# A change to a kernel

A Trainium2 kernel in raw Bass. Each change is traced through the code before it is run; then its result is given, and at the end why.

## The inputs

From the reference program:

~~~python
kernel_name = 'mk_adaln_ffn_d1_seqx_r4_ea4fd5'
_drawn_inputs = setup_inputs
def setup_inputs(seed: int=0):
    np.random.seed(seed)
    _w = jnp.asarray
    def _rec_inputs():
        import jax
        import jax.numpy as jnp
        _rk = jax.random.key(seed)
        x = -0.000125 + 0.9999 * jax.random.normal(jax.random.fold_in(_rk, 1), (32, 64, 1024), jnp.float32)
        _lenS = 64 - jax.random.randint(jax.random.fold_in(_rk, 7), (32,), 0, max(1, 64 // 4) + 1, jnp.int32)
        _lenS2 = 64 - jax.random.randint(jax.random.fold_in(_rk, 8), (32,), 0, max(1, 64 // 4) + 1, jnp.int32)
        itok_B_0_7 = jax.random.randint(jax.random.fold_in(_rk, 11), (32,), 0, 8, jnp.int32)
        return (x, itok_B_0_7)
    x, itok_B_0_7 = _rec_inputs()
    def _L0_cond_setup():
        import jax, jax.numpy as jnp
        import numpy as np
        TOP_K = 2
        LANG_BIAS = 5.0
        SCALING = 32.0 / 16.0
        LANGUAGE_PAD_ID = -1
        key = jax.random.key(seed)
        ks = jax.random.split(key, 6)
        B, T, D, O, E, R = (4, 512, 1024, 1024, 8, 16)
        x = jax.random.normal(ks[0], (B, T, D), dtype=jnp.float32)
        language_ids = jax.random.randint(ks[1], (B,), 0, E).astype(jnp.int64)
        W = jax.random.normal(ks[2], (O, D), dtype=jnp.float32) * (1.0 / np.sqrt(D))
        Wr = jax.random.normal(ks[3], (E, D), dtype=jnp.float32) * (1.0 / np.sqrt(D))
        A = jax.random.normal(ks[4], (E, R, D), dtype=jnp.float32) * (1.0 / np.sqrt(D))
        Bm = jax.random.normal(ks[5], (O, R), dtype=jnp.float32) * 0.0
        Bm = jnp.broadcast_to(Bm, (E, O, R)) + jax.random.normal(ks[5], (E, O, R), dtype=jnp.float32) * 0.02
        return {'x': x, 'language_ids': language_ids, 'W': W, 'Wr': Wr, 'A': A, 'B': Bm}
    _L0_cond_all = _L0_cond_setup()
    _L0_cond_in = {k: v for k, v in _L0_cond_all.items() if k in ('W', 'Wr', 'A', 'B')}
    del _L0_cond_all
    def _L0_ffn_setup():
        import jax, jax.numpy as jnp
        import numpy as np
        OUT, IN, RANK = (1024, 1024, 256)
        B, T = (4, 1024)
        key = jax.random.key(seed)
        kx, ku, ks, kv = jax.random.split(key, 4)
        x = jax.random.normal(kx, (B, T, IN), dtype=jnp.float32)
        U = jax.random.normal(ku, (OUT, RANK), dtype=jnp.float32) / np.sqrt(OUT)
        S = jax.random.uniform(ks, (RANK,), dtype=jnp.float32, minval=0.1, maxval=10.0)
        S = jnp.sort(S)[::-1]
        V = jax.random.normal(kv, (IN, RANK), dtype=jnp.float32) / np.sqrt(IN)
        return {'x': x, 'U': U, 'S': S, 'V': V}
    _L0_ffn_all = _L0_ffn_setup()
    _L0_ffn_in = {k: v for k, v in _L0_ffn_all.items() if k in ('U', 'S', 'V')}
    del _L0_ffn_all
    return {'x': x, 'itok_B_0_7': itok_B_0_7, 'L0_cond_W': _L0_cond_in['W'], 'L0_cond_Wr': _L0_cond_in['Wr'], 'L0_cond_A': _L0_cond_in['A'], 'L0_cond_B': _L0_cond_in['B'], 'L0_ffn_U': _L0_ffn_in['U'], 'L0_ffn_S': _L0_ffn_in['S'], 'L0_ffn_V': _L0_ffn_in['V']}
def setup_inputs(seed=0):
    import zlib
    import numpy as np
    out = dict(_drawn_inputs(seed))
    spreads = {}
    factors = {'L0_cond_Wr': 4.052}
    for name, (base, spread) in spreads.items():
        noise = np.random.default_rng([zlib.crc32(name.encode()), seed]).standard_normal(out[name].shape)
        drawn = base * np.exp(spread * noise) if base else spread * noise
        out[name] = jnp.asarray(drawn.astype(out[name].dtype))
    for name, factor in factors.items():
        out[name] = (out[name] * factor).astype(out[name].dtype)
    return out
~~~

## The kernel

This version passes the check below. Parts that the changes do not touch are left out, as marked.

~~~python
from contextlib import ExitStack
import concourse.bass as bass
from concourse import mybir
F32 = mybir.dt.float32
F32R = mybir.dt.float32r
I32 = mybir.dt.int32
U32 = mybir.dt.uint32
ALU = mybir.AluOpType
ACT = mybir.ActivationFunctionType
LANG_BIAS = 5.0
SCALING = 32.0 / 16.0
def adaln_ffn(nc, xt, x, ids, VW, W, AW, B, U, S, out):
    P = 128
    TILES, _, DC, _ = xt.shape
    D = DC * P
    E = 8
    ER = AW.shape[2] - E
    R = ER // E
    OC, _, HQ = W.shape
    O = OC * P
    RANK = U.shape[1] * P
    MC = RANK // P
    BANK = 512
    HALF = D // BANK
    CPB = BANK // P
    LOG = ER
    Z0 = ER + E
    COLS = ER + E + RANK
    TCOLS = ER + E + P
    MH = HQ // P
    WRING = 4
    XTR = 4
    XR = 6
    GATE_STEPS = 7
    FINS = 4
# ... lines 36 to 38 left out
    with ExitStack() as ctx:
        def sb(name, shape, dt):
            return ctx.enter_context(nc.sbuf_tensor(name, shape, dt))
        def bank(name):
            return ctx.enter_context(nc.psum_tensor(name, [P, BANK], F32))
        def sem(name):
            return ctx.enter_context(nc.semaphore(name))
        x_all = sb("x_all", [P, XR, D], F32)
        xt_raw = sb("xt_raw", [P, XTR, DC, P], F32)
        xT_hi = sb("xT_hi", [P, XTR, DC, P], F32R)
        xT_lo = sb("xT_lo", [P, XTR, DC, P], F32R)
# ... lines 50 to 63 left out
        bv_hi = sb("bv_hi", [P, RANK], F32R)
        bv_lo = sb("bv_lo", [P, RANK], F32R)
        ident = sb("ident", [P, P], F32)
# ... lines 67 to 81 left out
        gh = sb("gh", [P, 2, ER], F32)
        ghT_hi = sb("ghT_hi", [P, 2 * P], F32R)
        ghT_lo = sb("ghT_lo", [P, 2 * P], F32R)
        z_sb = sb("z_sb", [P, 2, P], F32)
        zs = sb("zs", [P, 5, P], F32)
        zh = w_hi[:, :, :].rearrange("p c n -> p (c n)")[:, 0:2 * 7 * P].rearrange("p (q j n) -> p q j n", q=2, j=7)
        zl = w_lo[:, :, :].rearrange("p c n -> p (c n)")[:, 0:2 * 7 * P].rearrange("p (q j n) -> p q j n", q=2, j=7)
        w_flat = w_raw[:, :, :].rearrange("p c n -> p (c n)")
        b_raw = w_flat[:, 0:OC * ER].rearrange("p (c n) -> p c n", c=OC)
        u_raw = w_flat[:, OC * ER:OC * ER + MC * O].rearrange("p (m o) -> p m o", m=MC)
        y = vw_raw[:, :, :].rearrange("p c n -> p (c n)")[:, 0:MC * O].rearrange("p (m o) -> p m o", m=MC)
        tsum = vw_raw[:, :, :].rearrange("p c n -> p (c n)")[:, MC * O:2 * MC * O].rearrange("p (j n) -> p j n", n=BANK)
        ups = vw_raw[:, :, :].rearrange("p c n -> p (c n)")[:, 2 * MC * O:2 * MC * O + 3 * BANK].rearrange(
# ... lines 95 to 97 left out
        pj = [bank("pj0"), bank("pj1")]
        fin = [bank(f"fin{n}") for n in range(FINS)]
        gt = bank("gt")
        zt = bank("zt")
        gt_both = gt[:, 0:2 * P]
        bv_ps = gt[:, RANK:2 * RANK]
        zt_v = zt[:, :].rearrange("p (m t n) -> p m t n", m=MC, t=2)
        vw_load = [sem(f"vw_load{k}") for k in range(OC)]
        vw_rest_load = sem("vw_rest_load")
        w_load = [sem(f"w_load{k}") for k in range(OC)]
# ... lines 108 to 135 left out
        bv_lo_done = sem("bv_lo_done")
        xt_hi = sem("xt_hi")
        xt_lo = sem("xt_lo")
# ... lines 139 to 142 left out
        exp_done = sem("exp_done")
        gh_done = sem("gh_done")
        gt_done = sem("gt_done")
        gt_hi = sem("gt_hi")
        gt_lo = sem("gt_lo")
        z_copied = sem("z_copied")
        zt_done = sem("zt_done")
        x22_copied = sem("x22_copied")
        sums_done = sem("sums_done")
        za_hi = sem("za_hi")
        za_lo = sem("za_lo")
        zb_hi = sem("zb_hi")
        zb_lo = sem("zb_lo")
# ... lines 156 to 165 left out
        LAST = TILES - 1
        PAIRS = TILES // 2
        LAG = 4
        PRODS = 7
        READS = 6
        ADDS = 3
        bank_a, bank_b, bank_c, bank_d = fin
        def w_chunk(i):
            return vw_raw[:, i // 2, RANK:RANK + HQ] if i % 2 == 0 else w_raw[:, i // 2, :]
        block = ctx.enter_context(nc.Block())
        @block.sync
        def _(sp):
            def load_w(k):
                sp.dma_start(w_raw[:, k, :], W[k, :, :]).then_inc(w_load[k], 16)
            def load_xt(t):
                if t >= XTR:
                    sp.wait_ge(xt_lo, t - XTR + 1)
                sp.dma_start(xt_raw[:, t % XTR, :, :], xt[t, :, :, :]).then_inc(xt_load[t % XTR], 16)
            def load_x(t):
                if t >= XR:
                    sp.wait_ge(stored[t % XR], 16 * (t // XR))
                sp.dma_start(x_all[:, t % XR, :], x_v[t, :, :]).then_inc(x_load[t % XR], 16)
            def store_pair(p):
                sp.wait_ge(fin_read, READS * p + 6)
                sp.dma_start(out_v[2 * p, :, :], x_all[:, (2 * p) % XR, :]).then_inc(stored[(2 * p) % XR], 16)
                sp.wait_ge(side_add, ADDS * p + 3)
                sp.dma_start(out_v[2 * p + 1, :, :], x_all[:, (2 * p + 1) % XR, :]).then_inc(stored[(2 * p + 1) % XR], 16)
# ... lines 193 to 208 left out
            for t in range(1, XTR):
                load_xt(t)
            sp.dma_start(s_col[:, :], S).then_inc(s_load, 16)
            sp.wait_ge(w_lo_done, 12)
            sp.dma_start(u_raw, U).then_inc(u_load, 16)
            load_xt(XTR)
            for t in range(LAG):
                load_x(t)
            load_xt(XTR + 1)
            for t in range(LAG, XR):
                load_x(t)
            for p in range(1, PAIRS):
                if 2 * p + XTR < TILES:
                    load_xt(2 * p + XTR)
                    load_xt(2 * p + 1 + XTR)
                if 2 * p >= XR:
                    load_x(2 * p)
                    load_x(2 * p + 1)
                if p >= 2:
                    store_pair(p - 2)
            p = PAIRS - 2
            sp.wait_ge(fin_read, READS * p + 4)
            sp.dma_start(out_v[2 * p, :, 0:BANK], x_all[:, (2 * p) % XR, 0:BANK]).then_inc(stored[(2 * p) % XR], 16)
            sp.wait_ge(fin_read, READS * p + 5)
            sp.wait_ge(side_add, ADDS * p + 3)
            sp.dma_start(out_v[2 * p + 1, :, :], x_all[:, (2 * p + 1) % XR, :]).then_inc(stored[(2 * p + 1) % XR], 16)
            sp.wait_ge(fin_read, READS * p + 6)
            sp.dma_start(out_v[2 * p, :, BANK:D], x_all[:, (2 * p) % XR, BANK:D]).then_inc(stored[(2 * p) % XR], 16)
            for n in range(5):
                t, lo, hi = ((LAST - 1, 0, BANK), (LAST - 1, BANK, D), (LAST, 0, BANK),
# ... lines 239 to 245 left out
        def _(pool):
            nc.gpsimd.memset(zeros[:, :].bitcast(F32), 0.0).then_inc(const, 1)
            nc.gpsimd.memset(ident[:, :], 0.0).then_inc(const, 1)
            pool.wait_ge(const, 2)
            nc.gpsimd.affine_select(out=ident[:, :], in_=ident[:, :], compare_op=ALU.not_equal, fill=1.0,
                                    base=0, pattern=[[-1, P]], channel_multiplier=1).then_inc(const, 1)
            for e in range(E):
                nc.gpsimd.memset(iota_e[:, e:e + 1], float(e)).then_inc(const, 1)
            def split_x(t):
                pool.wait_ge(xt_hi, t + 1)
                nc.gpsimd.tensor_sub(xT_lo[:, t % XTR, :, :], xt_raw[:, t % XTR, :, :],
                                     xT_hi[:, t % XTR, :, :].bitcast(F32)).then_inc(xt_lo, 1)
            def make_tsum(j):
                if j == 1:
                    pool.wait_ge(tsum_done, 1)
                if j == 3:
                    pool.wait_ge(tsum_done, 2)
                a, b = ((y[:, 0, BANK:], y[:, 0, 0:BANK]), (y[:, 1, BANK:], tsum[:, 0, :]),
                        (y[:, 1, BANK:], y[:, 0, BANK:]), (y[:, 1, 0:BANK], tsum[:, 1, :]))[j]
                nc.gpsimd.tensor_sub(tsum[:, j, :], a, b).then_inc(tsum_done, 1)
            def side(t, n, j):
                cols = slice(n * BANK, (n + 1) * BANK)
                pool.wait_ge(x_load[t % XR], 16 * (t // XR + 1))
                nc.gpsimd.tensor_add(x_all[:, t % XR, cols], x_all[:, t % XR, cols], ups[:, j, :]).then_inc(side_add, 1)
            def sides(p):
                pool.wait_ge(fin_read, READS * p + 1)
                side(2 * p + 1, 0, 1)
                side(2 * p, 1, 1)
                pool.wait_ge(fin_read, READS * p + 3)
                side(2 * p + 1, 1, 2)
            split_x(0)
            pool.wait_ge(w_lo_done, 2 * OC)
            split_x(1)
            split_x(2)
            split_x(3)
            pool.wait_ge(y_done, MC)
            make_tsum(0)
            make_tsum(1)
            pool.wait_ge(gh_done, 2)
            make_tsum(2)
            make_tsum(3)
# ... lines 287 to 300 left out
        def _(pe):
            def triple(dst, l_hi, l_lo, r_hi, r_lo, first, last, shared=False):
                nc.tensor.matmul(dst, l_hi, r_hi, start=first, stop=False, skip_group_check=shared)
                nc.tensor.matmul(dst, l_hi, r_lo, start=False, stop=False, skip_group_check=shared)
                return nc.tensor.matmul(dst, l_lo, r_hi, start=False, stop=last, skip_group_check=shared)
            def p_dst(h, m):
                j = MH * h + m
                return fin[j // 2][:, RANK * (j % 2):RANK * (j % 2 + 1)]
# ... lines 309 to 330 left out
            def p_chunk(i):
# ... lines 332 to 335 left out
                for m in range(MH):
# ... lines 337 to 339 left out
                    if k == OC - 1 and m % 2 == 1:
                        last.then_inc(p_ready, 1)
                if k < OC - 1:
                    last.then_inc(w_used, 1)
            def project(t):
                q, r = t % 2, t % XTR
                pe.wait_ge(xt_lo, t + 1)
                if t >= 2:
                    pe.wait_ge(gh_done, t - 1)
                    pe.wait_ge(z_copied, t - 1)
                for k in range(DC):
                    if t == 0 and k == 0:
                        pe.wait_ge(aw_lo, 1)
                    if t == 0 and k % 2 == 0:
                        pe.wait_ge(p_lo, k // 2 + 1)
                    last = triple(pj[q][:, 0:TCOLS], xT_hi[:, r, k, :], xT_lo[:, r, k, :],
                                  proj_hi[:, k, 0:TCOLS], proj_lo[:, k, 0:TCOLS], k == 0, k == DC - 1)
                    if t >= 2 and t % 2 == 0 and k == MH:
                        mix(t // 2 - 1)
                last.then_inc(pj_done, 1)
            def half_t(p):
                r = (2 * p) % XTR
                dst = zt_v[:, 1, :, :]
                for k in range(DC):
                    last = triple(dst, proj_hi[:, k, TCOLS:COLS], proj_lo[:, k, TCOLS:COLS],
                                  xT_hi[:, r:r + 2, k, :], xT_lo[:, r:r + 2, k, :], k == 0, False, shared=True)
                    if k == MH + 1:
                        pe.wait_ge(z_copied, 2 * p + 2)
                        for t in range(2):
                            nc.tensor.matmul(zt_v[:, 0, t, :], z_sb[:, t, :], ident[:, :], start=False, stop=False,
                                             is_transpose=True, skip_group_check=True)
                last.then_inc(xt_used, 1)
            def zt_free(p):
                pe.wait_ge(za_lo, p)
                pe.wait_ge(sums_done, 4 * p)
            def transpose_gh(p):
                pe.wait_ge(gh_done, 2 * p + 2)
                if p >= 1:
                    pe.wait_ge(gt_lo, p)
                for t in range(2):
                    last = nc.tensor.transpose(gt[:, t * P:(t + 1) * P], gh[:, t, :], ident[:, :])
                last.then_inc(gt_done, 1)
            def mix(p):
                if p == 0:
                    pe.wait_ge(bv_lo_done, 1)
                pe.wait_ge(gt_lo, p + 1)
                for m in range(MC):
                    cols = slice(m * P, (m + 1) * P)
                    last = triple(zt[:, 2 * m * P:2 * (m + 1) * P], bv_hi[:, cols], bv_lo[:, cols],
                                  ghT_hi[:, :], ghT_lo[:, :], False, True, shared=True)
                last.then_inc(zt_done, 1)
            def product(p, dst, x, y_hi, y_lo, first, last):
                q = p % 2
                triple(dst[:, :], zh[:, q, x, :], zl[:, q, x, :], y_hi, y_lo, first, last, shared=True).then_inc(prod, 1)
            def us(m, n):
                cols = slice(n * BANK, (n + 1) * BANK)
                return us_hi[:, m, cols], us_lo[:, m, cols]
            def t_of(j):
                return th[:, j, :], tl[:, j, :]
            def free_bank(p, read_count):
                if p >= 1:
                    pe.wait_ge(fin_read, READS * (p - 1) + read_count)
            def p1(p):
                pe.wait_ge(za_lo, p + 1)
                if p == 0:
                    pe.wait_ge(us_lo_done, 1)
                free_bank(p, 4)
                product(p, bank_a, 0, *us(0, 0), True, False)
            def p6(p):
                pe.wait_ge(zb_lo, p + 1)
                if p == 0:
                    pe.wait_ge(tl_done, 1)
                free_bank(p, 1)
                product(p, bank_b, 4, *t_of(1), True, True)
            def p7(p):
# ... lines 415 to 418 left out
            def p5(p):
                free_bank(p, 6)
                product(p, bank_d, 3, *t_of(0), True, False)
            def p2(p):
                if p == 0:
                    pe.wait_ge(us_lo_done, MC)
                pe.wait_ge(u_copied, p + 1)
                product(p, bank_a, 1, *us(1, 0), False, True)
            def p4(p):
                pe.wait_ge(fin_read, READS * p + 2)
                product(p, bank_c, 2, *t_of(3), False, True)
            def p3(p):
                pe.wait_ge(fin_read, READS * p + 3)
                product(p, bank_d, 6, *us(1, 1), False, True)
# ... lines 433 to 438 left out
            def second_part(p):
                p4(p)
                p3(p)
            def expand(q, dst, x, lo, hi):
                for m in range(MC):
                    last = triple(dst[:, 0:hi - lo], zh[:, q, x + m, :], zl[:, q, x + m, :],
                                  us_hi[:, m, lo:hi], us_lo[:, m, lo:hi], m == 0, m == MC - 1)
                last.then_inc(end_prod, 1)
# ... lines 447 to 466 left out
            for p in range(1, PAIRS):
# ... lines 468 to 472 left out
                    second_part(p - 2)
                zt_free(p)
                half_t(p)
                transpose_gh(p)
            p = PAIRS - 2
            q = (PAIRS - 1) % 2
            p1(p)
# ... lines 480 to 482 left out
            p5(p)
            p2(p)
            second_part(p)
            pe.wait_ge(za_lo, PAIRS)
            expand(q, bank_b, 0, 0, BANK)
            pe.wait_ge(fin_read, READS * p + 4)
            expand(q, bank_a, 0, BANK, D)
            pe.wait_ge(zb_lo, PAIRS)
            pe.wait_ge(fin_read, READS * p + 5)
            expand(q, bank_c, MC, 0, BANK)
# ... lines 493 to 497 left out
        def _(act):
# ... lines 499 to 516 left out
            def split_x(t):
                act.wait_ge(xt_load[t % XTR], 16 * (t // XTR + 1))
                if t >= XTR:
                    act.wait_ge(xt_used, (t - XTR) // 2 + 1)
                nc.scalar.copy(xT_hi[:, t % XTR, :, :], xt_raw[:, t % XTR, :, :]).then_inc(xt_hi, 1)
            def split_us(m):
                nc.scalar.copy(us_hi[:, m, :], y[:, m, :]).then_inc(us_hi_done, 1)
            def make_y(m):
                nc.scalar.activation(y[:, m, :], u_raw[:, m, :], ACT.Copy, scale=s_col[:, m:m + 1]).then_inc(y_done, 1)
            def split_t(b):
                act.wait_ge(tsum_done, 2 * b + 2)
                nc.scalar.copy(th[:, 2 * b:2 * b + 2, :], tsum[:, 2 * b:2 * b + 2, :]).then_inc(th_done, 1)
            def zh_free(p):
                if p >= 2:
                    act.wait_ge(prod, PRODS * (p - 1))
            def split_za(p):
                act.wait_ge(zt_done, p + 1)
                zh_free(p)
                nc.scalar.copy(zh[:, p % 2, 0:MC, :], zt_v[:, :, 0, :]).then_inc(za_hi, 1)
            def split_zb_plain(p):
                act.wait_ge(za_lo, p + 1)
                nc.scalar.copy(zh[:, p % 2, MC:2 * MC, :], zt_v[:, :, 1, :]).then_inc(zb_hi, 1)
            def copy_x22(p):
                if p >= 1:
                    act.wait_ge(zb_lo, p)
                nc.scalar.copy(zs[:, 0, :], zt_v[:, 1, 1, :]).then_inc(x22_copied, 1)
            def split_zb(p):
                act.wait_ge(sums_done, 4 * p + 4)
                nc.scalar.copy(zh[:, p % 2, 2:7, :], zs[:, :, :]).then_inc(zb_hi, 1)
            def copy_u(p):
                act.wait_ge(prod, PRODS * p + 1)
                if p >= 1:
                    act.wait_ge(fin_read, READS * (p - 1) + 1)
                nc.scalar.copy(ups[:, 0, :], bank_a[:, :]).then_inc(u_copied, 1)
            def split_gh(p):
                act.wait_ge(gt_done, p + 1)
                nc.scalar.copy(ghT_hi[:, :], gt_both).then_inc(gt_hi, 1)
            def copy_z(t):
                act.wait_ge(gate_step, GATE_STEPS * t + 1)
                nc.scalar.copy(z_sb[:, t % 2, :], pj[t % 2][:, Z0:TCOLS]).then_inc(z_copied, 1)
            def exp_top(s):
                act.wait_ge(dtop_ready, s + 1)
                nc.scalar.activation(etop[:, :], dtop[:, :], ACT.Exp, accum_out=esum[:, :]).then_inc(exp_done, 1)
            def pair(p):
                if p < PAIRS - 1:
                    split_x(2 * p + 2)
                split_za(p - 1)
                copy_x22(p - 1)
                copy_u(p - 2)
                copy_z(2 * p)
                exp_top(2 * p)
                split_zb(p - 1)
                if p < PAIRS - 1:
                    split_x(2 * p + 3)
                copy_z(2 * p + 1)
                exp_top(2 * p + 1)
                split_gh(p)
            first = RANK + P
            act.dma_start(vw_raw[:, 0, first:], VW[0, :, first:]).then_inc(vw_rest_load, 16)
            act.dma_start(vw_raw[:, 1, :], VW[1, :, :]).then_inc(vw_load[1], 16)
            act.wait_ge(const, 3 + E)
            nc.scalar.activation(esum[:, :], iota_e[:, 0:1], ACT.Exp).then_inc(act_warm, 1)
            act.wait_ge(act_warm, 1)
            for i in range(2 * OC):
                if i % 2 == 0:
# ... lines 582 to 605 left out
            act.wait_ge(bv_done, 1)
            nc.scalar.activation(bv_hi[:, :], bv_ps, ACT.Copy, scale=SCALING).then_inc(bv_hi_done, 1)
            split_t(0)
            copy_z(1)
            exp_top(1)
            act.wait_ge(y_done, 2)
            split_us(1)
            split_gh(0)
            split_x(4)
            split_za(0)
            copy_x22(0)
            split_t(1)
            copy_z(2)
            exp_top(2)
            split_zb(0)
            copy_z(3)
            exp_top(3)
            split_x(5)
            split_gh(1)
            for p in range(2, PAIRS):
                pair(p)
            copy_u(PAIRS - 2)
# ... lines 628 to 630 left out
        def _(dve):
# ... lines 632 to 645 left out
            def split_us(m):
                dve.wait_ge(us_hi_done, m + 1)
                nc.vector.tensor_sub(us_lo[:, m, :], y[:, m, :], us_hi[:, m, :].bitcast(F32)).then_inc(us_lo_done, 1)
# ... lines 649 to 658 left out
            def gates_top(s):
                q = s % 2
                n = GATE_STEPS * s
                dve.wait_ge(pj_done, s + 1)
                nc.vector.scalar_tensor_tensor(logit[:, :], target[:, s, :], LANG_BIAS, pj[q][:, LOG:LOG + E],
                                               ALU.mult, ALU.add).then_inc(gate_step, 1)
                nc.vector.drain()
                nc.vector.max(top[:, :], logit[:, :]).then_inc(gate_step, 1)
                nc.vector.drain()
                nc.vector.tensor_scalar(dtop[:, :], top[:, 0:2], top[:, 0:1], None, ALU.subtract).then_inc(dtop_ready, 1)
                nc.vector.max_index(top_i[:, :], top[:, :], logit[:, :]).then_inc(gate_step, 1)
                dve.wait_ge(gate_step, n + 3)
                nc.vector.tensor_tensor(chosen[:, :, :],
                                        iota_e[:, :].rearrange("p (o e) -> p o e", o=1).to_broadcast([P, 2, E]),
                                        top_i[:, 0:2].rearrange("p (j o) -> p j o", o=1).to_broadcast([P, 2, E]),
                                        ALU.is_equal).then_inc(gate_step, 1)
            def gates_apply(s):
                q = s % 2
                n = GATE_STEPS * s
                dve.wait_ge(exp_done, s + 1)
                nc.vector.reciprocal(rsum[:, :], esum[:, :]).then_inc(gate_step, 1)
                dve.wait_ge(gate_step, n + 4)
                nc.vector.tensor_tensor(pick[:, :, :], chosen[:, :, :],
                                        etop[:, :].rearrange("p (j o) -> p j o", o=1).to_broadcast([P, 2, E]),
                                        ALU.mult).then_inc(gate_step, 1)
                dve.wait_ge(gate_step, n + 6)
                nc.vector.tensor_add(gate[:, :], pick[:, 0, :], pick[:, 1, :]).then_inc(gate_step, 1)
                dve.wait_ge(gate_step, n + 7)
                nc.vector.scalar_tensor_tensor(gh[:, q, :].rearrange("p (e r) -> p e r", e=E),
                                               pj[q][:, 0:ER].rearrange("p (e r) -> p e r", e=E), rsum[:, :],
                                               gate[:, :].rearrange("p (e o) -> p e o", o=1).to_broadcast([P, E, R]),
                                               ALU.mult, ALU.mult).then_inc(gh_done, 1)
            def split_gh(p):
                dve.wait_ge(gt_hi, p + 1)
                nc.vector.tensor_sub(ghT_lo[:, :], gt_both, ghT_hi[:, :].bitcast(F32)).then_inc(gt_lo, 1)
            def split_t(b):
                dve.wait_ge(th_done, b + 1)
                nc.vector.tensor_sub(tl[:, 2 * b:2 * b + 2, :], tsum[:, 2 * b:2 * b + 2, :],
                                     th[:, 2 * b:2 * b + 2, :].bitcast(F32)).then_inc(tl_done, 1)
            def split_za(p):
                dve.wait_ge(za_hi, p + 1)
                if p < PAIRS - 1:
                    dve.wait_ge(x22_copied, p + 1)
                nc.vector.tensor_sub(zl[:, p % 2, 0:MC, :], zt_v[:, :, 0, :],
                                     zh[:, p % 2, 0:MC, :].bitcast(F32)).then_inc(za_lo, 1)
            def split_zb_plain(p):
                dve.wait_ge(zb_hi, p + 1)
                nc.vector.tensor_sub(zl[:, p % 2, MC:2 * MC, :], zt_v[:, :, 1, :],
                                     zh[:, p % 2, MC:2 * MC, :].bitcast(F32)).then_inc(zb_lo, 1)
            def sums(p):
                n = 4 * p
                nc.vector.tensor_add(zs[:, 1, :], zt_v[:, 0, 1, :], zs[:, 0, :]).then_inc(sums_done, 1)
                dve.wait_ge(sums_done, n + 1)
                nc.vector.tensor_sub(zs[:, 2, :], zs[:, 1, :], zt_v[:, 0, 0, :]).then_inc(sums_done, 1)
                dve.wait_ge(sums_done, n + 2)
                nc.vector.tensor_sub(zs[:, 3, :], zs[:, 0, :], zs[:, 2, :]).then_inc(sums_done, 1)
                nc.vector.tensor_sub(zs[:, 4, :], zt_v[:, 1, 0, :], zs[:, 2, :]).then_inc(sums_done, 1)
            def split_zb(p):
                dve.wait_ge(zb_hi, p + 1)
                nc.vector.tensor_sub(zl[:, p % 2, 2:7, :], zs[:, :, :],
                                     zh[:, p % 2, 2:7, :].bitcast(F32)).then_inc(zb_lo, 1)
            def up(p, j):
                if j == 1:
                    dve.wait_ge(u_copied, p + 1)
                dve.wait_ge(prod, PRODS * p + j + 1)
                if p >= 1:
                    dve.wait_ge(side_add, ADDS * (p - 1) + 1 + j)
                if j == 2:
                    dve.wait_ge(fin_read, READS * p + 1)
                nc.vector.tensor_add(ups[:, j, :], (bank_b if j == 1 else bank_c)[:, :], ups[:, j - 1, :]).then_inc(fin_read, 1)
            def residual(p, src, after, t, n):
                cols = slice(n * BANK, (n + 1) * BANK)
# ... lines 731 to 733 left out
            def xb1(p):
                residual(p, bank_d, 4, 2 * p + 1, 1)
            def xa0(p):
                residual(p, bank_a, 5, 2 * p, 0)
            def xb0(p):
                dve.wait_ge(side_add, ADDS * p + 1)
                residual(p, bank_c, 6, 2 * p + 1, 0)
            def xa1(p):
                dve.wait_ge(side_add, ADDS * p + 2)
                residual(p, bank_d, 7, 2 * p, 1)
            def residual_end(n, src, t, lo, hi):
                dve.wait_ge(x_load[t % XR], 16 * (t // XR + 1))
                dve.wait_ge(end_prod, n + 1)
                nc.vector.tensor_add(x_all[:, t % XR, lo:hi], src[:, 0:hi - lo], x_all[:, t % XR, lo:hi]).then_inc(end_read, 1)
            def pair_2():
                split_zb(0)
                split_us(1)
                split_za(1)
                up(0, 1)
                up(0, 2)
                sums(1)
                gates_top(4)
                gates_apply(4)
                xb1(0)
                xa0(0)
                gates_top(5)
                gates_apply(5)
                xb0(0)
                xa1(0)
                split_gh(2)
            def pair(p):
                split_zb(p - 2)
                split_za(p - 1)
                sums(p - 1)
                gates_top(2 * p)
                gates_apply(2 * p)
                up(p - 2, 1)
                up(p - 2, 2)
                xb1(p - 2)
                xa0(p - 2)
                gates_top(2 * p + 1)
                gates_apply(2 * p + 1)
                xb0(p - 2)
                xa1(p - 2)
                if p == PAIRS - 1:
                    split_zb(p - 1)
                split_gh(p)
            dve.wait_ge(vw_load[0], 16)
            nc.vector.tensor_copy(w_hi[:, 0, 0:P], w_chunk(0)[:, 0:P]).then_inc(w_first_hi, 1)
            for i in range(2 * OC):
# ... lines 784 to 801 left out
            nc.vector.scalar_tensor_tensor(bv_lo[:, :], bv_ps, SCALING, bv_hi[:, :].bitcast(F32),
                                           ALU.mult, ALU.subtract).then_inc(bv_lo_done, 1)
            split_us(0)
            gates_top(1)
            gates_apply(1)
            split_gh(0)
            split_t(0)
            split_za(0)
            sums(0)
            gates_top(2)
            gates_apply(2)
            gates_top(3)
            gates_apply(3)
            split_t(1)
            split_gh(1)
            pair_2()
            for p in range(3, PAIRS):
                pair(p)
# ... lines 820 to 833 left out
def kernel(**inputs):
# ... lines 835 to 837 left out
    P = 128
    x = np.ascontiguousarray(inputs["x"])
    NB, SEQ, D = x.shape
    TILES, DC = NB * SEQ // P, D // P
    A, Wr, B, U, S, V = (np.asarray(inputs[n]) for n in
                         ("L0_cond_A", "L0_cond_Wr", "L0_cond_B", "L0_ffn_U", "L0_ffn_S", "L0_ffn_V"))
    E, R, _ = A.shape
    O, RANK = V.shape
    OC = O // P
    W = np.asarray(inputs["L0_cond_W"]).reshape(P, OC, D)
# ... lines 848 to 861 left out
    for name, a in laid.items():
        a = np.ascontiguousarray(a)
        arrays["in_" + name] = a
        args.append(nc.dram_tensor("in_" + name, a.shape, mybir.dt.from_np(a.dtype), kind="ExternalInput").ap())
    out = nc.dram_tensor("out", x.shape, F32, kind="ExternalOutput")
# ... lines 867 to 870 left out
~~~

## The check

Each version is built for the chip and then run in the instruction-level simulator with its race detector on. The run must end, and the outputs must be finite and agree with the reference within bounds. A version can fail by a data race, a semaphore race, a deadlock, NaN or inf, wrong values, a read of memory that it has not written, or a refusal by the build. The simulator fills memory that was never written with NaN and refuses most reads of bytes that still belong to an earlier tile.

## Change 1, to the kernel above

~~~diff
--- before.py
+++ after.py
@@ -83,11 +83,13 @@
         ghT_hi = sb("ghT_hi", [P, 2 * P], F32R)
         ghT_lo = sb("ghT_lo", [P, 2 * P], F32R)
         z_sb = sb("z_sb", [P, 2, P], F32)
-        zs = sb("zs", [P, 5, P], F32)
         zh = w_hi[:, :, :].rearrange("p c n -> p (c n)")[:, 0:2 * 7 * P].rearrange("p (q j n) -> p q j n", q=2, j=7)
         zl = w_lo[:, :, :].rearrange("p c n -> p (c n)")[:, 0:2 * 7 * P].rearrange("p (q j n) -> p q j n", q=2, j=7)
         w_flat = w_raw[:, :, :].rearrange("p c n -> p (c n)")
         b_raw = w_flat[:, 0:OC * ER].rearrange("p (c n) -> p c n", c=OC)
+        zs = w_flat[:, 0:8 * P].rearrange("p (j n) -> p j n", n=P)
+        blk = w_flat[:, 8 * P:16 * P].rearrange("p (q m n) -> p q m n", q=2, m=4)
+        tr = w_flat[:, 16 * P:24 * P].rearrange("p (q m n) -> p q m n", q=2, m=4)
         u_raw = w_flat[:, OC * ER:OC * ER + MC * O].rearrange("p (m o) -> p m o", m=MC)
         y = vw_raw[:, :, :].rearrange("p c n -> p (c n)")[:, 0:MC * O].rearrange("p (m o) -> p m o", m=MC)
         tsum = vw_raw[:, :, :].rearrange("p c n -> p (c n)")[:, MC * O:2 * MC * O].rearrange("p (j n) -> p j n", n=BANK)
@@ -99,9 +101,9 @@
         fin = [bank(f"fin{n}") for n in range(FINS)]
         gt = bank("gt")
         zt = bank("zt")
-        gt_both = gt[:, 0:2 * P]
         bv_ps = gt[:, RANK:2 * RANK]
-        zt_v = zt[:, :].rearrange("p (m t n) -> p m t n", m=MC, t=2)
+        zt_bank = [zt, gt]
+        zt_v = [b[:, :].rearrange("p (m t n) -> p m t n", m=MC, t=2) for b in zt_bank]
         vw_load = [sem(f"vw_load{k}") for k in range(OC)]
         vw_rest_load = sem("vw_rest_load")
         w_load = [sem(f"w_load{k}") for k in range(OC)]
@@ -143,11 +145,16 @@
         exp_done = sem("exp_done")
         gh_done = sem("gh_done")
         gt_done = sem("gt_done")
+        blk_done = sem("blk_done")
+        tr_load = sem("tr_load")
+        tr_diag = sem("tr_diag")
         gt_hi = sem("gt_hi")
         gt_lo = sem("gt_lo")
         z_copied = sem("z_copied")
         zt_done = sem("zt_done")
-        x22_copied = sem("x22_copied")
+        z_half_copied = sem("z_half_copied")
+        zb_copied = sem("zb_copied")
+        z0_done = sem("z0_done")
         sums_done = sem("sums_done")
         za_hi = sem("za_hi")
         za_lo = sem("za_lo")
@@ -166,6 +173,9 @@
         LAST = TILES - 1
         PAIRS = TILES // 2
         LAG = 4
+        SQ = 32
+        SQS = P // SQ
+        MOVES = 16 * SQS * (SQS - 1)
         PRODS = 7
         READS = 6
         ADDS = 3
@@ -217,6 +227,13 @@
             load_xt(XTR + 1)
             for t in range(LAG, XR):
                 load_x(t)
+            def move_blocks(p):
+                sp.wait_ge(blk_done, 3 * p)
+                for i in range(SQS):
+                    for j in range(SQS):
+                        if i != j:
+                            sp.dma_start(tr[SQ * j:SQ * (j + 1), p % 2, :, SQ * i:SQ * (i + 1)],
+                                         blk[SQ * i:SQ * (i + 1), p % 2, :, SQ * j:SQ * (j + 1)]).then_inc(tr_load, 16)
             for p in range(1, PAIRS):
                 if 2 * p + XTR < TILES:
                     load_xt(2 * p + XTR)
@@ -224,6 +241,8 @@
                 if 2 * p >= XR:
                     load_x(2 * p)
                     load_x(2 * p + 1)
+                if p < PAIRS - 1:
+                    move_blocks(p)
                 if p >= 2:
                     store_pair(p - 2)
             p = PAIRS - 2
@@ -255,6 +274,13 @@
                 pool.wait_ge(xt_hi, t + 1)
                 nc.gpsimd.tensor_sub(xT_lo[:, t % XTR, :, :], xt_raw[:, t % XTR, :, :],
                                      xT_hi[:, t % XTR, :, :].bitcast(F32)).then_inc(xt_lo, 1)
+            def split_x_half(t, h):
+                pool.wait_ge(xt_hi, t + 1)
+                ks = slice(h * MH, (h + 1) * MH)
+                op = nc.gpsimd.tensor_sub(xT_lo[:, t % XTR, ks, :], xt_raw[:, t % XTR, ks, :],
+                                          xT_hi[:, t % XTR, ks, :].bitcast(F32))
+                if h == 1:
+                    op.then_inc(xt_lo, 1)
             def make_tsum(j):
                 if j == 1:
                     pool.wait_ge(tsum_done, 1)
@@ -273,7 +299,8 @@
                 side(2 * p, 1, 1)
                 pool.wait_ge(fin_read, READS * p + 3)
                 side(2 * p + 1, 1, 2)
-            split_x(0)
+            split_x_half(0, 0)
+            split_x_half(0, 1)
             pool.wait_ge(w_lo_done, 2 * OC)
             split_x(1)
             split_x(2)
@@ -346,6 +373,7 @@
                 pe.wait_ge(xt_lo, t + 1)
                 if t >= 2:
                     pe.wait_ge(gh_done, t - 1)
+                if 2 <= t < 4:
                     pe.wait_ge(z_copied, t - 1)
                 for k in range(DC):
                     if t == 0 and k == 0:
@@ -354,30 +382,37 @@
                         pe.wait_ge(p_lo, k // 2 + 1)
                     last = triple(pj[q][:, 0:TCOLS], xT_hi[:, r, k, :], xT_lo[:, r, k, :],
                                   proj_hi[:, k, 0:TCOLS], proj_lo[:, k, 0:TCOLS], k == 0, k == DC - 1)
-                    if t >= 2 and t % 2 == 0 and k == MH:
+                    if t == 2 and k == MH:
+                        mix(0)
+                    if t >= 5 and t % 2 == 1 and k == MH:
                         mix(t // 2 - 1)
                 last.then_inc(pj_done, 1)
             def half_t(p):
                 r = (2 * p) % XTR
-                dst = zt_v[:, 1, :, :]
+                dst = zt_v[p % 2][:, 1, :, :]
                 for k in range(DC):
                     last = triple(dst, proj_hi[:, k, TCOLS:COLS], proj_lo[:, k, TCOLS:COLS],
                                   xT_hi[:, r:r + 2, k, :], xT_lo[:, r:r + 2, k, :], k == 0, False, shared=True)
-                    if k == MH + 1:
-                        pe.wait_ge(z_copied, 2 * p + 2)
+                    if k == MH + 1 and (p == 0 or p == PAIRS - 1):
+                        pe.wait_ge(z_copied, 2 if p == 0 else 4)
                         for t in range(2):
-                            nc.tensor.matmul(zt_v[:, 0, t, :], z_sb[:, t, :], ident[:, :], start=False, stop=False,
+                            nc.tensor.matmul(zt_v[p % 2][:, 0, t, :], z_sb[:, t, :], ident[:, :], start=False, stop=False,
                                              is_transpose=True, skip_group_check=True)
                 last.then_inc(xt_used, 1)
             def zt_free(p):
-                pe.wait_ge(za_lo, p)
-                pe.wait_ge(sums_done, 4 * p)
+                if p == 1:
+                    pe.wait_ge(bv_lo_done, 1)
+                if p == 2:
+                    pe.wait_ge(za_lo, 1)
+                if p >= 2:
+                    pe.wait_ge(sums_done, 4 * (p - 1))
+                if p >= 3:
+                    pe.wait_ge(z_half_copied, p - 2)
             def transpose_gh(p):
+                dst = gt if p == 0 else pj[0]
                 pe.wait_ge(gh_done, 2 * p + 2)
-                if p >= 1:
-                    pe.wait_ge(gt_lo, p)
                 for t in range(2):
-                    last = nc.tensor.transpose(gt[:, t * P:(t + 1) * P], gh[:, t, :], ident[:, :])
+                    last = nc.tensor.transpose(dst[:, t * P:(t + 1) * P], gh[:, t, :], ident[:, :])
                 last.then_inc(gt_done, 1)
             def mix(p):
                 if p == 0:
@@ -385,7 +420,7 @@
                 pe.wait_ge(gt_lo, p + 1)
                 for m in range(MC):
                     cols = slice(m * P, (m + 1) * P)
-                    last = triple(zt[:, 2 * m * P:2 * (m + 1) * P], bv_hi[:, cols], bv_lo[:, cols],
+                    last = triple(zt_bank[p % 2][:, 2 * m * P:2 * (m + 1) * P], bv_hi[:, cols], bv_lo[:, cols],
                                   ghT_hi[:, :], ghT_lo[:, :], False, True, shared=True)
                 last.then_inc(zt_done, 1)
             def product(p, dst, x, y_hi, y_lo, first, last):
@@ -400,14 +435,16 @@
                 if p >= 1:
                     pe.wait_ge(fin_read, READS * (p - 1) + read_count)
             def p1(p):
-                pe.wait_ge(za_lo, p + 1)
                 if p == 0:
+                    pe.wait_ge(za_lo, 1)
                     pe.wait_ge(us_lo_done, 1)
+                else:
+                    pe.wait_ge(zb_lo, p + 1)
                 free_bank(p, 4)
                 product(p, bank_a, 0, *us(0, 0), True, False)
             def p6(p):
-                pe.wait_ge(zb_lo, p + 1)
                 if p == 0:
+                    pe.wait_ge(zb_lo, 1)
                     pe.wait_ge(tl_done, 1)
                 free_bank(p, 1)
                 product(p, bank_b, 4, *t_of(1), True, True)
@@ -473,7 +510,7 @@
                     second_part(p - 2)
                 zt_free(p)
                 half_t(p)
-                transpose_gh(p)
+            transpose_gh(PAIRS - 1)
             p = PAIRS - 2
             q = (PAIRS - 1) % 2
             p1(p)
@@ -483,7 +520,7 @@
             p5(p)
             p2(p)
             second_part(p)
-            pe.wait_ge(za_lo, PAIRS)
+            pe.wait_ge(za_lo, 2)
             expand(q, bank_b, 0, 0, BANK)
             pe.wait_ge(fin_read, READS * p + 4)
             expand(q, bank_a, 0, BANK, D)
@@ -532,25 +569,38 @@
             def split_za(p):
                 act.wait_ge(zt_done, p + 1)
                 zh_free(p)
-                nc.scalar.copy(zh[:, p % 2, 0:MC, :], zt_v[:, :, 0, :]).then_inc(za_hi, 1)
+                nc.scalar.copy(zh[:, p % 2, 0:MC, :], zt_v[p % 2][:, :, 0, :]).then_inc(za_hi, 1)
             def split_zb_plain(p):
-                act.wait_ge(za_lo, p + 1)
-                nc.scalar.copy(zh[:, p % 2, MC:2 * MC, :], zt_v[:, :, 1, :]).then_inc(zb_hi, 1)
-            def copy_x22(p):
-                if p >= 1:
-                    act.wait_ge(zb_lo, p)
-                nc.scalar.copy(zs[:, 0, :], zt_v[:, 1, 1, :]).then_inc(x22_copied, 1)
+                act.wait_ge(za_lo, 2)
+                nc.scalar.copy(zh[:, p % 2, MC:2 * MC, :], zt_v[p % 2][:, :, 1, :]).then_inc(zb_hi, 1)
+            def copy_half(p):
+                act.wait_ge(zt_done, p + 1)
+                act.wait_ge(zb_lo, p)
+                nc.scalar.copy(zs[:, 1:3, :], zt_v[p % 2][:, 1, :, :]).then_inc(z_half_copied, 1)
             def split_zb(p):
                 act.wait_ge(sums_done, 4 * p + 4)
-                nc.scalar.copy(zh[:, p % 2, 2:7, :], zs[:, :, :]).then_inc(zb_hi, 1)
+                if p == 0:
+                    nc.scalar.copy(zh[:, 0, 2:7, :], zs[:, 2:7, :]).then_inc(zb_hi, 1)
+                else:
+                    zh_free(p)
+                    nc.scalar.copy(zh[:, p % 2, :, :], zs[:, 0:7, :]).then_inc(zb_hi, 1)
+            def split_gh_moved(p):
+                act.wait_ge(tr_load, MOVES * p)
+                act.wait_ge(tr_diag, SQS * p)
+                nc.scalar.copy(ghT_hi[:, :], tr[:, p % 2, 0:2, :]).then_inc(gt_hi, 1)
+            def move_diagonal(p):
+                act.wait_ge(blk_done, 3 * p)
+                for i in range(SQS):
+                    rows = slice(SQ * i, SQ * (i + 1))
+                    nc.scalar.copy(tr[rows, p % 2, :, rows], blk[rows, p % 2, :, rows]).then_inc(tr_diag, 1)
             def copy_u(p):
                 act.wait_ge(prod, PRODS * p + 1)
                 if p >= 1:
                     act.wait_ge(fin_read, READS * (p - 1) + 1)
                 nc.scalar.copy(ups[:, 0, :], bank_a[:, :]).then_inc(u_copied, 1)
             def split_gh(p):
-                act.wait_ge(gt_done, p + 1)
-                nc.scalar.copy(ghT_hi[:, :], gt_both).then_inc(gt_hi, 1)
+                act.wait_ge(gt_done, 1 if p == 0 else 2)
+                nc.scalar.copy(ghT_hi[:, :], (gt if p == 0 else pj[0])[:, 0:2 * P]).then_inc(gt_hi, 1)
             def copy_z(t):
                 act.wait_ge(gate_step, GATE_STEPS * t + 1)
                 nc.scalar.copy(z_sb[:, t % 2, :], pj[t % 2][:, Z0:TCOLS]).then_inc(z_copied, 1)
@@ -560,17 +610,22 @@
             def pair(p):
                 if p < PAIRS - 1:
                     split_x(2 * p + 2)
-                split_za(p - 1)
-                copy_x22(p - 1)
                 copy_u(p - 2)
-                copy_z(2 * p)
+                if p == PAIRS - 1:
+                    copy_z(2 * p)
                 exp_top(2 * p)
-                split_zb(p - 1)
                 if p < PAIRS - 1:
                     split_x(2 * p + 3)
-                copy_z(2 * p + 1)
+                split_gh_moved(p - 1)
+                copy_half(p - 1)
+                split_zb(p - 1)
+                if p == PAIRS - 1:
+                    copy_z(2 * p + 1)
                 exp_top(2 * p + 1)
-                split_gh(p)
+                if p < PAIRS - 1:
+                    move_diagonal(p)
+                else:
+                    split_gh(p)
             first = RANK + P
             act.dma_start(vw_raw[:, 0, first:], VW[0, :, first:]).then_inc(vw_rest_load, 16)
             act.dma_start(vw_raw[:, 1, :], VW[1, :, :]).then_inc(vw_load[1], 16)
@@ -613,15 +668,13 @@
             split_gh(0)
             split_x(4)
             split_za(0)
-            copy_x22(0)
+            nc.scalar.copy(zs[:, 2, :], zt_v[0][:, 1, 1, :]).then_inc(zb_copied, 1)
             split_t(1)
-            copy_z(2)
             exp_top(2)
             split_zb(0)
-            copy_z(3)
             exp_top(3)
+            move_diagonal(1)
             split_x(5)
-            split_gh(1)
             for p in range(2, PAIRS):
                 pair(p)
             copy_u(PAIRS - 2)
@@ -672,6 +725,11 @@
                                         iota_e[:, :].rearrange("p (o e) -> p o e", o=1).to_broadcast([P, 2, E]),
                                         top_i[:, 0:2].rearrange("p (j o) -> p j o", o=1).to_broadcast([P, 2, E]),
                                         ALU.is_equal).then_inc(gate_step, 1)
+            def turn_z(t):
+                nc.vector.transpose(blk[:, (t // 2) % 2, 2 + t % 2, :], pj[t % 2][:, Z0:TCOLS]).then_inc(blk_done, 1)
+            def turn_gh(p):
+                dve.wait_ge(gh_done, 2 * p + 2)
+                nc.vector.transpose(blk[:, p % 2, 0:2, :], gh[:, :, :]).then_inc(blk_done, 1)
             def gates_apply(s):
                 q = s % 2
                 n = GATE_STEPS * s
@@ -690,33 +748,52 @@
                                                ALU.mult, ALU.mult).then_inc(gh_done, 1)
             def split_gh(p):
                 dve.wait_ge(gt_hi, p + 1)
-                nc.vector.tensor_sub(ghT_lo[:, :], gt_both, ghT_hi[:, :].bitcast(F32)).then_inc(gt_lo, 1)
+                nc.vector.tensor_sub(ghT_lo[:, :], (gt if p == 0 else pj[0])[:, 0:2 * P],
+                                     ghT_hi[:, :].bitcast(F32)).then_inc(gt_lo, 1)
+            def split_gh_moved(p):
+                dve.wait_ge(gt_hi, p + 1)
+                nc.vector.tensor_sub(ghT_lo[:, :].rearrange("p (t n) -> p t n", t=2), tr[:, p % 2, 0:2, :],
+                                     ghT_hi[:, :].bitcast(F32).rearrange("p (t n) -> p t n", t=2)).then_inc(gt_lo, 1)
             def split_t(b):
                 dve.wait_ge(th_done, b + 1)
                 nc.vector.tensor_sub(tl[:, 2 * b:2 * b + 2, :], tsum[:, 2 * b:2 * b + 2, :],
                                      th[:, 2 * b:2 * b + 2, :].bitcast(F32)).then_inc(tl_done, 1)
             def split_za(p):
-                dve.wait_ge(za_hi, p + 1)
-                if p < PAIRS - 1:
-                    dve.wait_ge(x22_copied, p + 1)
-                nc.vector.tensor_sub(zl[:, p % 2, 0:MC, :], zt_v[:, :, 0, :],
+                dve.wait_ge(za_hi, 1 if p == 0 else 2)
+                if p == 0:
+                    dve.wait_ge(zb_copied, 1)
+                nc.vector.tensor_sub(zl[:, p % 2, 0:MC, :], zt_v[p % 2][:, :, 0, :],
                                      zh[:, p % 2, 0:MC, :].bitcast(F32)).then_inc(za_lo, 1)
             def split_zb_plain(p):
                 dve.wait_ge(zb_hi, p + 1)
-                nc.vector.tensor_sub(zl[:, p % 2, MC:2 * MC, :], zt_v[:, :, 1, :],
+                nc.vector.tensor_sub(zl[:, p % 2, MC:2 * MC, :], zt_v[p % 2][:, :, 1, :],
                                      zh[:, p % 2, MC:2 * MC, :].bitcast(F32)).then_inc(zb_lo, 1)
+            def sums_first():
+                nc.vector.tensor_add(zs[:, 3, :], zt_v[0][:, 0, 1, :], zs[:, 2, :]).then_inc(sums_done, 1)
+                dve.wait_ge(sums_done, 1)
+                nc.vector.tensor_sub(zs[:, 4, :], zs[:, 3, :], zt_v[0][:, 0, 0, :]).then_inc(sums_done, 1)
+                dve.wait_ge(sums_done, 2)
+                nc.vector.tensor_sub(zs[:, 5, :], zs[:, 2, :], zs[:, 4, :]).then_inc(sums_done, 1)
+                nc.vector.tensor_sub(zs[:, 6, :], zt_v[0][:, 1, 0, :], zs[:, 4, :]).then_inc(sums_done, 1)
             def sums(p):
                 n = 4 * p
-                nc.vector.tensor_add(zs[:, 1, :], zt_v[:, 0, 1, :], zs[:, 0, :]).then_inc(sums_done, 1)
+                dve.wait_ge(zt_done, p + 1)
+                dve.wait_ge(tr_load, MOVES * p)
+                dve.wait_ge(tr_diag, SQS * p)
+                dve.wait_ge(z_half_copied, p)
+                nc.vector.tensor_add(zs[:, 0:8:7, :], zt_v[p % 2][:, 0, :, :], tr[:, p % 2, 2:4, :]).then_inc(z0_done, 1)
+                dve.wait_ge(z0_done, p)
+                nc.vector.tensor_add(zs[:, 3, :], zs[:, 7, :], zs[:, 2, :]).then_inc(sums_done, 1)
                 dve.wait_ge(sums_done, n + 1)
-                nc.vector.tensor_sub(zs[:, 2, :], zs[:, 1, :], zt_v[:, 0, 0, :]).then_inc(sums_done, 1)
+                nc.vector.tensor_sub(zs[:, 4, :], zs[:, 3, :], zs[:, 0, :]).then_inc(sums_done, 1)
                 dve.wait_ge(sums_done, n + 2)
-                nc.vector.tensor_sub(zs[:, 3, :], zs[:, 0, :], zs[:, 2, :]).then_inc(sums_done, 1)
-                nc.vector.tensor_sub(zs[:, 4, :], zt_v[:, 1, 0, :], zs[:, 2, :]).then_inc(sums_done, 1)
+                nc.vector.tensor_sub(zs[:, 5, :], zs[:, 2, :], zs[:, 4, :]).then_inc(sums_done, 1)
+                nc.vector.tensor_sub(zs[:, 6, :], zs[:, 1, :], zs[:, 4, :]).then_inc(sums_done, 1)
             def split_zb(p):
                 dve.wait_ge(zb_hi, p + 1)
-                nc.vector.tensor_sub(zl[:, p % 2, 2:7, :], zs[:, :, :],
-                                     zh[:, p % 2, 2:7, :].bitcast(F32)).then_inc(zb_lo, 1)
+                first = 2 if p == 0 else 0
+                nc.vector.tensor_sub(zl[:, p % 2, first:7, :], zs[:, first:7, :],
+                                     zh[:, p % 2, first:7, :].bitcast(F32)).then_inc(zb_lo, 1)
             def up(p, j):
                 if j == 1:
                     dve.wait_ge(u_copied, p + 1)
@@ -745,39 +822,45 @@
                 dve.wait_ge(x_load[t % XR], 16 * (t // XR + 1))
                 dve.wait_ge(end_prod, n + 1)
                 nc.vector.tensor_add(x_all[:, t % XR, lo:hi], src[:, 0:hi - lo], x_all[:, t % XR, lo:hi]).then_inc(end_read, 1)
+            def gates(t):
+                gates_top(t)
+                if 2 <= t < TILES - 2:
+                    turn_z(t)
+                gates_apply(t)
             def pair_2():
                 split_zb(0)
                 split_us(1)
-                split_za(1)
                 up(0, 1)
                 up(0, 2)
+                split_gh_moved(1)
+                xb1(0)
+                gates(4)
                 sums(1)
-                gates_top(4)
-                gates_apply(4)
-                xb1(0)
+                gates(5)
+                turn_gh(2)
                 xa0(0)
-                gates_top(5)
-                gates_apply(5)
                 xb0(0)
                 xa1(0)
-                split_gh(2)
+                split_zb(1)
             def pair(p):
-                split_zb(p - 2)
-                split_za(p - 1)
-                sums(p - 1)
-                gates_top(2 * p)
-                gates_apply(2 * p)
+                gates(2 * p)
                 up(p - 2, 1)
                 up(p - 2, 2)
+                split_gh_moved(p - 1)
                 xb1(p - 2)
                 xa0(p - 2)
-                gates_top(2 * p + 1)
-                gates_apply(2 * p + 1)
-                xb0(p - 2)
-                xa1(p - 2)
-                if p == PAIRS - 1:
+                sums(p - 1)
+                gates(2 * p + 1)
+                if p < PAIRS - 1:
+                    turn_gh(p)
+                    xb0(p - 2)
+                    xa1(p - 2)
                     split_zb(p - 1)
-                split_gh(p)
+                else:
+                    split_zb(p - 1)
+                    xb0(p - 2)
+                    xa1(p - 2)
+                    split_gh(p)
             dve.wait_ge(vw_load[0], 16)
             nc.vector.tensor_copy(w_hi[:, 0, 0:P], w_chunk(0)[:, 0:P]).then_inc(w_first_hi, 1)
             for i in range(2 * OC):
@@ -807,13 +890,11 @@
             split_gh(0)
             split_t(0)
             split_za(0)
-            sums(0)
-            gates_top(2)
-            gates_apply(2)
-            gates_top(3)
-            gates_apply(3)
+            sums_first()
+            gates(2)
+            gates(3)
+            turn_gh(1)
             split_t(1)
-            split_gh(1)
             pair_2()
             for p in range(3, PAIRS):
                 pair(p)
~~~

### Trace

1. Diff in order.
 - `zs`, `blk` and `tr` become views of `w_flat`.
 - `gt_both` goes, and `zt_bank = [zt, gt]` alternates by pair.
 - Semaphores `blk_done`, `tr_load`, `tr_diag`, `z_half_copied`, `zb_copied` and `z0_done` are new; `x22_copied` goes.
 - SP gains `move_blocks(p)`, 12 DMAs for each p in 1..6.
 - Pool splits x tile 0 in halves.
 - PE moves `mix` to odd t (except `mix(0)`, still at t=2), limits z transposes to p=0 and 7, and sends the last gh transpose to `pj[0]`. `zt_free`, `p1`, `p6` and final `za_lo` waits change.
 - ACT gains `copy_half`, `split_gh_moved` and `move_diagonal`; `pair` is reordered.
 - DVE gains `turn_z`, `turn_gh` and `sums_first`; `sums`, `pair_2` and `pair` are reordered.

2. Space and aliasing. MH=4, HQ=512, OC=8, so `w_flat` has 4096 elements. `zs` is 0:1024 (over `b_raw`), `blk` 1024:2048 and `tr` 2048:3072 (over `u_raw`). Can they overwrite live data? ACT's first `zs` write follows its wait on `bv_done`; the split of B is not printed. `u_raw` is last read by `make_y`. Pool waits `y_done >= MC` before `make_tsum(0)`, DVE `split_t(0)` depends on that, and `turn_z(2)` comes later. That orders `blk` and then `tr`.

3. Layout. DVE transposes 32×32 blocks, each staying in place. The move sends `blk[32i rows, 32j cols]` to `tr[32j rows, 32i cols]` for i≠j, and ACT copies i=j: a full 128×128 transpose. DMA steps partitions in dim 0 only. ACT slices start at 0/32/64/96.

4. Counts. Each middle pair gives two `turn_z` and one `turn_gh`: `blk_done` 3p. MOVES = 16·4·3 = 192, matching 12 DMAs of 16. Can p+1's DMAs meet p's wait? They need `blk_done 3(p+1)`, hence `turn_gh(p+1)`, which follows `sums(p)` and its full `tr_load` wait. ACT's wait for p precedes `gt_hi`, which DVE awaits before that point. No early fill.

5. Reuse of `blk`/`tr`. `turn_z(2p)` overwrites the slot read by pair p-2's DMAs and diagonal copies; `sums(p-2)` waited for both. `tr` slot p%2 was read by `split_gh_moved(p-2)` on both engines and by `sums(p-2)`, all before `turn_gh(p)`.

6. PSUM banks. `half_t(1)` starts in `gt`, which held bv and the first gh transposes. `bv_lo_done` covers bv; `mix(0)` in `project(2)` waited `gt_lo 1`, covering both reads of columns 0:256. `half_t(2)` in `zt` needs `za_lo 1` and `sums_done 4`; DVE had waited `zb_copied`. For p=3 it needs `sums_done 8` and `z_half_copied 1`, exactly `sums(1)` and `copy_half(1)`. For p=7 it needs 24 and 5, which match `sums(5)` and `copy_half(5)`.

7. Written bits. With no z transposes in middle pairs, what does `mix` add to in columns 0:256? `half_t` opens with start=True. The Trainium skill's PSUM page says this clears bits over the whole bank, so the first mix matmul overwrites and the following ones accumulate. Columns 256:512 have bits set and accumulate onto `half_t`. The other parity's `half_t` is in another bank.

8. Bank collision. `copy_half(p)` on ACT and the first op of `sums(p)` on DVE read one bank. DVE waits `z_half_copied >= p` first. `turn_z` reads `pj` only for t=2..13, and ACT's `copy_z` now serves only 0, 1, 14 and 15. Both remaining `zs` extraction readers at p=0 are ordered by `zb_copied`.

9. Arithmetic. `zs[:, 0:8:7]` is rows 0 and 7, first half for t=0 and 1. Rows 1,2 are the second half for t=0,1. Row 3 = row 7 + row 2, row 4 = row 3 − row 0, row 5 = row 2 − row 4, row 6 = row 1 − row 4. These equal the old formulas, and rows 0:7 land in `zh` 0..6 in the old order. Each DVE read-after-write has `z0_done` or `sums_done` between; the final two rows reach `split_zb` through `sums_done 4p+4` and `zb_hi`.

10. `zs`, `zh` and `ghT` reuse. `copy_half(p)` waits `zb_lo p`, so both readers of pair p-1 finished. `split_zb` now calls `zh_free(p)`; `zl` follows through `zb_hi`. `split_gh_moved(p)` no longer waits on PE transposes: can `mix(p-1)` still read `ghT_hi`? ACT's `copy_half(p-1)` waited `zt_done p`, and at p=1 `split_za(0)` waited `zt_done 1`. Closed for hi, and for lo through `gt_hi`.

11. `pj` reuse. `project(t)` for t>=4 waits `gh_done t-1`. `turn_z(t-2)` has its own increment on `blk_done` but precedes the gh write in DVE's FIFO queue. The read is over. `transpose_gh(7)` writes `pj[0]` after `gh_done 16`, and `half_t(7)` has already waited `z_copied 4`.

12. Deadlock, pair p. Could DVE `sums(p-1)` before `gates(2p+1)` cycle? It needs `zt_done p` from `mix(p-1)` in `project(2p+1)`, which needs `gt_lo p` from `split_gh_moved(p-1)`, placed earlier on DVE. ACT gets there after `exp_top(2p)`. The `up`, `xb1` and `xa0` waits need first_part(p-2), which with its call site is not printed; the old DVE order also needed it before `gates_top(2p+1)`, fitting a place before `project(2p+1)`. Its `zb_lo p-1` comes from the end of pair p-1.

13. SP and startup. `move_blocks(p)` waits for `gates(2p+1)`; tiles 2p+2 and 2p+3 were loaded at iteration p-1, and 2p+4 and 2p+5 before the wait. `load_x(2p)` waits on `store_pair(p-3)`, issued at iteration p-1. In ACT startup `move_diagonal(1)` precedes `split_x(5)`, but `turn_gh(1)` needs only tiles 2 and 3. In `pair_2`, `xb1(0)` needs four products and p=0 waits on no bank there. No cycle appears.

14. Ends. `gt_done` is 1 then 2; `gt_hi` reaches 8; `za_hi`/`za_lo` reach 2; `zb_hi`/`zb_lo` reach 8. The final waits match. mix(7)'s call is not printed; `zt_done 8` matches the unchanged sequence.

15. Pool halves. The first half has no increment. Each Q7 core serves its own partitions in order and an instruction completes only when all cores are done, so the second half's increment covers both.

16. Operands. `sums` takes one PSUM and one SBUF input. Transposing fp32 into SBUF and reading PSUM at 4 bytes is allowed. ACT `split_gh_moved` copies `[P,2,128]` to `[P,256]`: equal counts, differing ranks. Whether the builder objects, the Trainium skill does not say; no fault can rest on it.

17. Weighing. No printed line yields a fault. The riskiest new access is the reuse of `tr`/`blk` under one counter `tr_load`, closed by `dve.wait_ge(tr_load, MOVES * p)` before `turn_gh(p+1)`. Residual risk lies in the rank mismatch and unprinted call sites. The forecast is a pass.

Verdict before the run: it passes the check (chance of passing: 80 in 100).

### Result

The version deadlocked.

~~~text
DeadlockException: Deadlock detected!
simulate(): machine quiescent with 43 timeline(s) still parked — deadlock:
  core 0 I-110: parked on SemWait { wait: SyncWait { sync_type: semaphore, id: 168, ant_name: Some("blk_done"), wait_mode: sem_ge_imm, wait_value: Some(6), wait_reg: None }, receive_overhead_ns: 0 }
  core 0 I-1696: parked on SemWait { wait: SyncWait { sync_type: semaphore, id: 164, ant_name: Some("dtop_ready"), wait_mode: sem_ge_imm, wait_value: Some(5), wait_reg: None }, receive_overhead_ns: 8 }
  core 0 I-2026: parked on SemWait { wait: SyncWait { sync_type: semaphore, id: 171, ant_name: Some("gt_hi"), wait_mode: sem_ge_imm, wait_value: Some(2), wait_reg: None }, receive_overhead_ns: 7 }
  core 0 I-303: parked on SemWait { wait: SyncWait { sync_type: semaphore, id: 189, ant_name: Some("fin_read"), wait_mode: sem_ge_imm, wait_value: Some(3), wait_reg: None }, receive_overhead_ns: 8 }
  core 0 I-869: parked on SemWait { wait: SyncWait { sync_type: semaphore, id: 172, ant_name: Some("gt_lo"), wait_mode: sem_ge_imm, wait_value: Some(2), wait_reg: None }, receive_overhead_ns: 29 }
[cut]
~~~

## Trying a fix

VectorE is parked on `gt_hi` 2, in `split_gh_moved(1)` of `pair_2`. Only ScalarE's `split_gh_moved(1)` supplies it, and in `pair(2)` that call stands after `exp_top(4)`. ScalarE is parked there on `dtop_ready` 5, which `gates_top(4)` gives, and `pair_2` calls `gates(4)` after its own `split_gh_moved(1)` and `xb1(0)`. The two engines wait on each other. The rest follows: `mix(1)` wants `gt_lo` 2, Pool wants `fin_read` 3 from `xb1(0)`, and SP's `move_blocks(2)` wants `blk_done` 6. Step 12 judged the order of `pair(p)`, where `gates(2 * p)` comes first; the reordered `pair_2` differs. A repair has to put `gates(4)` before `split_gh_moved(1)` on VectorE. Moving ScalarE's call instead would alter `pair` for every p. The startup and `pair(p)` do not share the slip.

~~~diff
--- before.py
+++ after.py
@@ -833,7 +833,7 @@
                 up(0, 1)
                 up(0, 2)
+                gates(4)
                 split_gh_moved(1)
                 xb1(0)
-                gates(4)
                 sums(1)
                 gates(5)
~~~

`gates(4)` needs `pj_done` 5, and TensorE is already past `project(4)`. It then gives `dtop_ready` 5, ScalarE runs `exp_top(4)` and reaches `split_gh_moved(1)`, and `gt_hi` 2 and `gt_lo` 2 follow. The order among the `fin_read` increments, the gates and the `sums` calls stays, so no count changes. `turn_z(4)` comes earlier, but it is the first write of its `blk` slot. The main risk is a race or deadlock in later pairs that this early stop hid. Chance of passing: 80 in 100.

The patched version passed the check.

The run confirms the cycle and that the check passes with `gates(4)` ahead of the `gt_hi` wait (not run on a chip). The patch cures the fault and keeps the change; `xb1(0)` now follows `gates(4)`, so the forecast's "stays" holds only within each group of calls. "A repair has to" is too strong and "would alter `pair` for every p" is false: a condition on p, as in `if p == PAIRS - 1:`, could confine a move on ScalarE.

## Why change 1 failed

The rule comes from the code: each engine stops at its own wait, so an increment placed behind that wait cannot release the engine that must end it. Before the change, ACT and DVE both ran `split_gh(1)` before their pair 2, and `split_gh(2)` stood last in it on both. A chip would hang too: the Trainium skill's page on debugging hangs names unsatisfiable semaphore waits as a cause.

The trace in hindsight. Step 12 is the first false step. It closed `sums(p-1)` with "`split_gh_moved(p-1)`, placed earlier on DVE. ACT gets there after `exp_top(2p)`" for a general p, but in `pair_2` `gates(4)` stands after `split_gh_moved(1)`. The step never asked what `exp_top(4)` needs there.

Step 13 did visit `pair_2`, but tested only `xb1(0)` and concluded "No cycle appears". It skipped `split_gh_moved(1)`, the line directly above. Writing ACT's `pair(2)` order beside DVE's `pair_2` order would have shown two waits, each standing ahead of the increment that the other needs. Step 17's "No printed line yields a fault" and its choice of `tr_load` as the riskiest point fall with them. The patched `pair_2` has `gates(4)` ahead of `split_gh_moved(1)`, the order of those two calls that step 12 had assumed.

To carry over. When a change moves cross-engine steps in a software pipeline that has a separately written transition body such as `pair_2`, lay both engines' orders for that exact pair side by side. Check that no wait stands ahead of an increment on which that wait itself depends, directly or through another engine; the steady-state order does not vouch for the transition.
